# Two-layer edge-weighted graph convolution on scalar and vector node features

A Trainium2 kernel in raw Bass, and a series of changes to it. Each change is traced through the code, then its result is given.

A setup block normalises the node rows in `X` into `H`, applies the first node linear maps, stores the mapped rows as a table in DRAM and prepares the edge window offsets in `place_i`. `edge_passes(layer)` then runs 116 groups of seven 128-edge tiles per pass: Pool gathers source rows into four slots of `g`, TensorE and ScalarE form the edge weights in layer 0, VectorE builds the selection matrix `sel` and, in layer 0, the products, and TensorE sums the selected rows into `sums`. VectorE turns each sum into `turned`, `lin2` maps four groups at once into `lin_ps`, and `accumulate` adds each result into a 32-node window of `acc`. Between the two edge passes a block applies the gate, adds the result into `X`, normalises again, stores the second table and adds `H` into `X`; a last block adds the second layer's output and writes it out. Semaphores whose counts keep rising over groups and passes, through `f = q + it`, order the engines.

## The inputs

The reference program's inputs, by name, type and shape:

~~~text
x: float32 [3125, 160]
src: int32 [103125]
dst: int32 [103125]
edge_attr_4: float32 [103125, 4]
edge_attr_64: float32 [103125, 64]
node_vec1: float32 [3125, 1]
L0_gnn_lin1_ws: float32 [64, 64]
L0_gnn_lin1_wv: float32 [32, 32]
L0_gnn_fc_w1: float32 [64, 64]
L0_gnn_fc_w2: float32 [64, 224]
L0_gnn_sc_ws: float32 [64, 96]
L0_gnn_sc_wv: float32 [32, 32]
L0_gnn_lin2_ws: float32 [96, 96]
L0_gnn_lin2_wv: float32 [128, 32]
L1_gnn_W1: float32 [64, 64]
L1_gnn_W2: float32 [32, 64]
L1_gnn_W3: float32 [64, 32]
L1_gnn_W4: float32 [32, 32]
L1_gnn_W5: float32 [32, 32]
L1_gnn_Ws: float32 [64, 64]
L1_gnn_Wv: float32 [32, 32]
~~~

## The kernel

This version passes the check below. Parts that the changes do not touch are left out, as marked.

~~~python
import numpy as np
from contextlib import ExitStack
import concourse.bass as bass
from concourse import mybir
F32 = mybir.dt.float32
I32 = mybir.dt.int32
ALU = mybir.AluOpType
ACT = mybir.ActivationFunctionType
AXX = mybir.AxisListType.X
RMAX = bass.bass_isa.ReduceOp.max
P = 128
N = 3125
E = 103125
NT = -(-N // P)
NPAD = NT * P
S_CH, V_CH = 64, 32
VC = 3 * V_CH
D = S_CH + VC
W_N = 2 * S_CH + 3 * V_CH
S_OUT = 96
PRE = S_OUT + VC
MSG = 2 * S_CH + 3 * VC
TILES = 7
CHUNKS = ((0, 4), (4, 7))
GROUP = TILES * P
UNROLL = 4
GROUPS = -(-E // GROUP)
ITERS = GROUPS // UNROLL
assert GROUPS == ITERS * UNROLL
E_PAD = GROUPS * GROUP
REAL = -(-E // P) - (GROUPS - 1) * TILES
TOP, LOW = (0, 1, 4, 5), (2, 3, 6)
HID = len(TOP) * P
HALVES = 2
PAIR = UNROLL // HALVES
WIN = 32
ACC_W = NPAD + WIN
EPS = 1e-5
C_W1, C_W3, C_W4, C_W5, C_W2 = 0, S_CH, S_CH + VC, S_CH + 2 * VC, S_CH + 3 * VC
SUM_N = (MSG - C_W4, D)
PLANES = tuple(n // WIN for n in SUM_N)
S_ALL, V_ALL = S_OUT + S_CH, 2 * VC
REACH = [(0, S_OUT), (0, S_OUT), (0, PRE)] + [(S_OUT, PRE)] * 5
assert S_OUT == VC
ROWS = (S_OUT, D // 2)
PLANES_OF = (((0, 1, 2), (2, 3, 4, 5, 6, 7)), (tuple(range(PLANES[1])),) * 2)
BATCH = 5
ROOTS = 3
def build(nc, x, node_vec, src_idx, dst_idx, edge_sh, edge_feat, ident, iota, lin_sc, lin_sc_scale,
          fc1, fc2, big0, big0_scale, l1_pair, l1_pair_scale, l1_out, l1_out_scale, out):
    table = [nc.dram_tensor(f"node_table_{l}", (NPAD, D), F32, kind="Internal").ap() for l in range(2)]
# ... lines 52 to 55 left out
    with ctx:
        def sb(name, shape, dt=F32, scope=ctx):
            return scope.enter_context(nc.sbuf_tensor(name, shape, dt))
        def sem(name):
            return ctx.enter_context(nc.semaphore(name))
        acc = [sb(f"acc{l}", [ROWS[l], 2, ACC_W]) for l in range(2)]
        X = sb("X", [P, NT, D])
# ... lines 63 to 85 left out
        def load_feat(sp, chunk, h):
            sp.dma_start(feat[:, h, :], edge_feat[bass.ds(chunk, 1), :, :].rearrange("a p c -> (a p) c")).then_inc(feat_in[h], 16)
        def spread(dve, tiles, n, done, ready):
            for t in tiles:
                last = nc.vector.bn_stats(stats[:, t, :], X[:, t, :])
            last.then_inc(done, 1)
            dve.wait_ge(done, n + 1)
            aggregated(tiles, ready)
        def aggregated(tiles, ready):
            for t in tiles:
                last = nc.vector.bn_aggr(mean_var[:, t, :], stats[:, t, :])
            last.then_inc(ready, 1)
        def root(tiles, ready):
            nc.scalar.activation(rstd[:, tiles[0]:tiles[-1] + 1], mean_var[:, tiles[0]:tiles[-1] + 1, 1], ACT.Sqrt,
                                 bias=eps_col[:, 0:1]).then_inc(ready, 1)
        def normalise(H, t):
            return nc.vector.tensor_scalar(H[:, t, :], X[:, t, :], mean_var[:, t, 0:1], rstd[:, t:t + 1],
                                           ALU.subtract, ALU.mult)
        def windows(then):
            wide = [P, GROUPS, TILES]
            then(nc.vector.tensor_tensor(rel[:].rearrange("p (g t) -> p g t", t=TILES),
                                         dst[:].rearrange("p (g t) -> p g t", t=TILES),
                                         first[:].unsqueeze(2).to_broadcast(wide), ALU.subtract))
            then(nc.vector.tensor_copy(place[:], first[0:1, :]))
            then(nc.vector.tensor_copy(place_i[:], place[:]))
        with ExitStack() as st:
            H = sb("h0", [P, NT, D], scope=st)
# ... lines 113 to 127 left out
            tp = st.enter_context(nc.psum_tensor("tp", [P, 2, 2, 256], F32))
            mm = st.enter_context(nc.psum_tensor("mm", [P, 4, 512], F32))
            cp = st.enter_context(nc.psum_tensor("cp", [P, 2, 512], F32))
            BANKS, LAG, MID = 4, 3, 10
# ... lines 132 to 159 left out
            with nc.Block() as block:
                @block.sync
                def _(sp):
                    for b, tiles in enumerate(batches):
                        sp.dma_start(X[:, tiles[0]:tiles[-1] + 1, :], x_v[:, tiles[0]:tiles[-1] + 1, :]).then_inc(x_in[b], 16)
                        if b == 0:
                            sp.dma_start(a_col[:], node_vec).then_inc(lin_in, 16)
                    sp.dma_start(dst[:], dst_idx).then_inc(dst_in, 16)
                    sp.dma_start(pair, l1_pair).then_inc(w_in, 16)
                    sp.dma_start(pair_k, l1_pair_scale).then_inc(w_in, 16)
                    sp.dma_start(wout[:], l1_out).then_inc(w_in, 16)
                    sp.dma_start(wout_k[:], l1_out_scale).then_inc(w_in, 16)
                    sp.dma_start(big0_sb[:], big0).then_inc(w_in, 16)
                    sp.dma_start(big_k, big0_scale).then_inc(w_in, 16)
                    sp.dma_start(iota_sb[:], iota).then_inc(edges_in, 16)
                    sp.dma_start(fc1_sb[:], fc1).then_inc(edges_in, 16)
                    sp.dma_start(fc2_sb[:], fc2).then_inc(edges_in, 16)
                    sp.dma_start(sh[:], edge_sh).then_inc(edges_in, 16)
                    sp.dma_start(src[:], src_idx).then_inc(src_in, 16)
                    for h in range(HALVES):
                        load_feat(sp, h, h)
                    for b, tiles in enumerate(batches):
                        at = slice(tiles[0], tiles[-1] + 1)
                        sp.wait_ge(rows_ready, tiles[-1] + 1)
                        sp.dma_start(table_v[0][:, at, :], H[:, at, :]).then_inc(rows_out, 16)
                    sp.wait_ge(rows_out, 16 * len(batches))
                    sp.wait_ge(edges_in, 64)
                    sp.wait_ge(src_in, 16)
                @block.gpsimd
                def _(pool):
                    nc.gpsimd.memset(acc[1][:], 0.0).then_inc(acc_clear, 1)
                    nc.gpsimd.memset(acc[0][:, :, NPAD:ACC_W], 0.0).then_inc(acc_clear, 1)
                    pool.wait_ge(w_in, 6 * 16)
                    nc.gpsimd.tensor_tensor(big0_sb[:], big0_sb[:], big_k, ALU.mult).then_inc(big0_ready, 1)
                    pool.wait_ge(least_ready, 1)
                    nc.gpsimd.partition_all_reduce(both[:].rearrange("p a g -> p (a g)"),
                                                   least[:].rearrange("p a g -> p (a g)"), P, RMAX).then_inc(both_ready, 1)
                    pool.wait_ge(windows_set, 1)
                    pool.wait_ge(big0_ready, 1)
                    pool.wait_ge(acc_clear, 2)
                @block.vector
                def _(dve):
                    n = [0]
                    def then(ins):
                        n[0] += 1
                        ins.then_inc(setup_step, 1)
                        dve.wait_ge(setup_step, n[0])
                    nc.vector.memset(eps_col[:], EPS).then_inc(eps_set, 1)
                    def spread_batch(b):
                        dve.wait_ge(x_in[b], 16)
                        spread(dve, batches[b], b, stats_step, var_ready)
# ... lines 211 to 214 left out
                    for t in range(NT + LAG):
# ... lines 216 to 251 left out
                        if t == MID + 9:
                            windows(then)
                            nc.vector.tensor_copy(place_i[:], place[:]).then_inc(windows_set, 1)
                @block.scalar
                def _(act):
                    act.dma_start(lin[:], lin_sc).then_inc(lin_in, 16)
                    act.dma_start(lin_k[:], lin_sc_scale).then_inc(lin_in, 16)
                    act.dma_start(ident_sb[:], ident).then_inc(lin_in, 16)
                    act.wait_ge(eps_set, 1)
                    def root_batch(b):
                        act.wait_ge(var_ready, b + 1)
                        root(batches[b], root_ready)
                    root_batch(0)
                    root_batch(1)
                    for t in range(NT + LAG):
                        if t < NT:
                            act.wait_ge(hT_turned, t + 1)
                            if t >= 2:
                                act.wait_ge(lin_done, t - 1)
                            nc.scalar.activation(hT[:, t % 2, :, :], tp[:, t % 2, :, 0:P], ACT.Relu).then_inc(hT_ready, 1)
                        if t >= LAG:
                            u = t - LAG
                            act.wait_ge(rows_ready, u + 1)
                            got = mm[0:S_OUT, u % BANKS, D:D + 2 * P].rearrange("p (r n) -> p r n", r=2)
                            nc.scalar.activation(acc[0][:, :, u * P:(u + 1) * P], got, ACT.Copy).then_inc(sc_ready, 1)
                        if t % BATCH == 3 and t // BATCH + 2 < len(batches):
                            root_batch(t // BATCH + 2)
                        if t == MID:
                            for m in range(PLANES[1]):
                                act.wait_ge(comp_done, m + 1)
                                nc.scalar.activation(big1_sb[:, m, :], cp[:, m % 2, 0:D], ACT.Copy).then_inc(comp_copied, 1)
                @block.tensor
                def _(pe):
                    pe.wait_ge(lin_ready, 1)
                    for t in range(NT + 1):
                        if t < NT:
                            pe.wait_ge(h0_ready, t + 1)
                            if t >= 2:
                                pe.wait_ge(hT_ready, t - 1)
                            nc.tensor.transpose(tp[:, t % 2, 0, 0:P], H[:, t, 0:P], ident_sb[:])
                            nc.tensor.transpose(tp[:, t % 2, 1, 0:P], H[:, t, D - P:D], ident_sb[:]).then_inc(hT_turned, 1)
                        if t >= 1:
                            u = t - 1
                            pe.wait_ge(hT_ready, u + 1)
                            if u >= BANKS:
                                pe.wait_ge(rows_ready, u - BANKS + 1)
                                pe.wait_ge(sc_ready, u - BANKS + 1)
                            to = mm[:, u % BANKS, :]
                            for c, (rows, cols) in enumerate(((slice(S_OUT, S_ALL), slice(0, S_CH)),
                                                              (slice(S_ALL, S_ALL + VC), slice(S_CH, D)))):
                                nc.tensor.matmul(to[:, cols], hT[:, u % 2, c, :], lin[:, rows], start=True, stop=True)
                            for c, rows in enumerate((slice(0, S_OUT), slice(S_ALL + VC, S_ALL + V_ALL))):
                                last = nc.tensor.matmul(to[0:S_OUT, D + c * P:D + (c + 1) * P], lin[:, rows], hT[:, u % 2, c, :],
                                                        start=True, stop=True)
                            last.then_inc(lin_done, 1)
                        if t == MID:
                            pe.wait_ge(weights_ready, 1)
                            for m in range(PLANES[1]):
                                if m >= 2:
                                    pe.wait_ge(comp_copied, m - 1)
                                for c in range(2):
                                    last = nc.tensor.matmul(cp[:, m % 2, 0:D], pair[:, 2 * m + c, :], wout[:, c, :],
                                                            start=(c == 0), stop=(c == 1))
                                last.then_inc(comp_done, 1)
        def edge_passes(layer):
            L = f"l{layer}_"
            own_weights = layer == 0
            width, planes, rows_out, big = SUM_N[layer], PLANES[layer], ROWS[layer], (big0_sb, big1_sb)[layer]
            with ExitStack() as st:
                g = sb(L + "g", [P, UNROLL, TILES, D], scope=st)
                hot = sb(L + "hot", [P, 2, TILES, WIN], scope=st)
                sel = sb(L + "sel", [P, 2, TILES, 4 * WIN], scope=st)
                turned = sb(L + "turned", [P, UNROLL, planes, WIN], scope=st)
                sums = st.enter_context(nc.psum_tensor(L + "sums", [P, 2, 512], F32))
                lin_ps = st.enter_context(nc.psum_tensor(L + "lin_ps", [P, 2, 256], F32))
                if own_weights:
                    hid = sb(L + "hid", [P, 2, HID], scope=st)
                    prod = sb(L + "prod", [P, 2, TILES, MSG], scope=st)
                    hid_ps = st.enter_context(nc.psum_tensor(L + "hid_ps", [P, HID], F32))
                    w_ps = st.enter_context(nc.psum_tensor(L + "w_ps", [P, 2, 4, 256], F32))
                gathered = [sem(L + f"gathered{u}") for u in range(UNROLL)]
                hid_done = sem(L + "hid_done")
                silu_done = sem(L + "silu_done")
                w_done = sem(L + "w_done")
                prod_done = sem(L + "prod_done")
                hot_done = sem(L + "hot_done")
                sel_done = sem(L + "sel_done")
                agg_done = sem(L + "agg_done")
                turn_done = sem(L + "turn_done")
                lin2_done = sem(L + "lin2_done")
                acc_done = sem(L + "acc_done")
                gather_begun = sem(L + "gather_begun")
                pass_left = sem(L + "pass_left")
                def passes(eng):
                    total = eng.value_load(turns_i[0:1, 2:3], min_val=ITERS, max_val=ITERS * (-(-N // WIN)))
                    return eng.Fori(0, total, ITERS)
                def pass_over(eng, q):
                    end = eng.snap(UNROLL * q + GROUPS)
                    eng.wait_ge(acc_done, end)
                    eng.sem_inc(pass_left, 1)
                def stages(eng, q, stage, last):
                    for s in range(UNROLL):
                        stage(q, 0, s, s)
                    with eng.Fori(1, ITERS - 1) as it:
                        f = eng.snap(q + it)
                        for o in range(UNROLL):
                            stage(f, it, o, None)
                    f = eng.snap(q + (ITERS - 1))
                    for s in range(GROUPS - UNROLL, last):
                        stage(f, ITERS - 1, s - (GROUPS - UNROLL), s)
                with nc.Block() as block:
                    @block.sync
                    def _(sp):
                        with passes(sp) as q:
                            if own_weights:
                                with sp.Fori(0, ITERS - 1) as it:
                                    f = sp.snap(q + it)
                                    for h in range(HALVES):
                                        chunk = sp.snap(HALVES * it + (HALVES + h))
                                        used = sp.snap(UNROLL * f + (h + 1) * PAIR)
                                        sp.wait_ge(hid_done, used)
                                        load_feat(sp, chunk, h)
                                f = sp.snap(q + (ITERS - 1))
                                for h in range(HALVES):
                                    used = sp.snap(UNROLL * f + (h + 1) * PAIR)
                                    sp.wait_ge(hid_done, used)
                                    load_feat(sp, h, h)
                                pass_over(sp, q)
                                end = sp.snap(16 * f + 32)
                                for h in range(HALVES):
                                    sp.wait_ge(feat_in[h], end)
                                sp.sem_inc(pass_left, 1)
                    @block.gpsimd
                    def _(pool):
                        def gather(f, it, u):
                            if it:
                                used = pool.snap((2 if own_weights else 1) * (UNROLL * f + (u + 1 - UNROLL)))
                                pool.wait_ge(prod_done if own_weights else agg_done, used)
                                pool.sem_inc(gather_begun, 1)
                            tiles = TILES if UNROLL * it + u < GROUPS - 1 else REAL
                            for j in range(tiles):
                                at = TILES * (UNROLL * it + u) + j
                                nc.gpsimd.indirect_dma_start(
                                    out=g[:, u, j, :], out_offset=None, in_=table[layer],
                                    in_offset=bass.IndirectOffsetOnAxis(ap=src[:, at:at + 1], axis=0),
                                ).then_inc(gathered[u], 16)
                            if tiles < TILES:
                                nc.gpsimd.dma_start(g[0:1, u, TILES - 1, :], table[layer][0:1, :]).then_inc(gathered[u], 16 * (TILES - tiles))
                        with passes(pool) as q:
                            for it in range(ITERS):
                                f = pool.snap(q + it)
                                for u in range(UNROLL):
                                    gather(f, it, u)
                            pass_over(pool, q)
                    @block.scalar
                    def _(act):
                        def silu(f, o, s):
                            act.wait_ge(hid_done, UNROLL * f + (o + 1))
                            if s is None or s >= 2:
                                act.wait_ge(w_done, 2 * UNROLL * f + (2 * o - 2))
                            nc.scalar.activation(hid[:, o % 2, :], hid_ps[:], ACT.Silu,
                                                 scale=float(S_CH) ** -0.5).then_inc(silu_done, 1)
                        def stage(f, it, o, s):
                            if s == 0:
                                silu(f, 0, 0)
                            if s is None or s + 1 < GROUPS:
                                silu(f, o + 1, None if s is None else s + 1)
                        if own_weights:
                            with passes(act) as q:
                                stages(act, q, stage, GROUPS - 1)
                                pass_over(act, q)
                    @block.vector
                    def _(dve):
                        def select(f, it, o, s):
                            if s is None or s >= 2:
                                dve.wait_ge(agg_done, UNROLL * f + (o - 1))
                            at = bass.ds(UNROLL * TILES * it + TILES * o, TILES)
                            nc.vector.tensor_tensor(hot[:, o % 2, :, :], iota_sb[:].unsqueeze(1).to_broadcast([P, TILES, WIN]),
                                                    rel[:, at].unsqueeze(2).to_broadcast([P, TILES, WIN]),
                                                    ALU.is_equal).then_inc(hot_done, 1)
                            dve.wait_ge(hot_done, UNROLL * f + (o + 1))
                            nc.vector.tensor_tensor(sel[:, o % 2, :, :].rearrange("p t (k n) -> p t k n", k=4),
                                                    hot[:, o % 2, :, :].unsqueeze(2).to_broadcast([P, TILES, 4, WIN]),
                                                    sh[:, at, :].unsqueeze(3).to_broadcast([P, TILES, 4, WIN]),
                                                    ALU.mult).then_inc(sel_done, 1)
                        def products(f, o, h):
                            u = o % UNROLL
                            dve.wait_ge(w_done, 2 * UNROLL * f + (2 * o + h + 1))
                            if h == 0:
                                dve.wait_ge(gathered[u], 16 * TILES * f + 16 * TILES * (o // UNROLL + 1))
                            a, b = CHUNKS[h]
                            n = b - a
                            w = w_ps[:, h, 0:n, :]
                            rows = g[:, u, a:b, :]
                            to = prod[:, o % 2, a:b, :]
                            s_cols = to[:, :, 0:S_CH]
                            both = bass.AP(s_cols.tensor, s_cols.offset,
                                           [*s_cols.ap[0:2], [C_W2 - C_W1, 2], s_cols.ap[2]])
                            for j in range(3):
                                nc.vector.tensor_tensor(
                                    to[:, :, C_W3 + j * VC:C_W3 + (j + 1) * VC].rearrange("p t (i c) -> p t i c", i=3),
                                    w[:, :, 2 * S_CH + j * V_CH:2 * S_CH + (j + 1) * V_CH].unsqueeze(2).to_broadcast([P, n, 3, V_CH]),
                                    rows[:, :, S_CH:D].rearrange("p t (i c) -> p t i c", i=3),
                                    ALU.mult)
                            nc.vector.tensor_tensor(
                                both,
                                w[:, :, 0:2 * S_CH].rearrange("p t (j c) -> p t j c", j=2),
                                rows[:, :, 0:S_CH].unsqueeze(2).to_broadcast([P, n, 2, S_CH]),
                                ALU.mult).then_inc(prod_done, 1)
                        def turn(f, o, s):
                            dve.wait_ge(agg_done, UNROLL * f + (o + 1))
                            if o % UNROLL == 0 and s != 0:
                                dve.wait_ge(lin2_done, f)
                            nc.vector.transpose(turned[:, o % UNROLL, :, :].rearrange("p c n -> p (c n)"),
                                                sums[:, o % 2, 0:width]).then_inc(turn_done, 1)
                        def accumulate(f, it, o, end):
                            at = it if end else it - 1
                            base = dve.value_load(place_i[0:1, bass.ds(UNROLL * at + o, 1)], min_val=0, max_val=NPAD)
                            if o == 0:
                                dve.wait_ge(lin2_done, f + end)
                            else:
                                dve.wait_ge(acc_done, UNROLL * f + (o if end else o - UNROLL))
                            to = acc[layer][:, :, bass.ds(base, WIN)]
                            nc.vector.tensor_tensor(to, to, lin_ps[0:rows_out, :, o * WIN:(o + 1) * WIN], ALU.add).then_inc(acc_done, 1)
                        def stage(f, it, o, s):
                            if s is None or s < GROUPS:
                                select(f, it, o, s)
                                if own_weights:
                                    products(f, o, 0)
                                    products(f, o, 1)
                            if s is None or 1 <= s <= GROUPS:
                                turn(f, o - 1, None if s is None else s - 1)
                            if o % UNROLL >= 2 and (s is None or s >= UNROLL):
                                for c in range(2):
                                    accumulate(f, it, 2 * (o % UNROLL - 2) + c, 1 if o >= UNROLL else 0)
                        with passes(dve) as q:
                            stages(dve, q, stage, GROUPS + 4)
                            pass_over(dve, q)
                            nc.vector.tensor_scalar(rel[:], rel[:], float(WIN), None, ALU.subtract)
                            nc.vector.tensor_scalar(place[:], place[:], float(WIN), float(NPAD), ALU.add, ALU.min)
                            dve.drain()
                            nc.vector.tensor_copy(place_i[:], place[:])
                            dve.drain()
                    @block.tensor
                    def _(pe):
                        def hidden(f, o, s):
                            half, within = divmod(o % UNROLL, PAIR)
                            if within == 0:
                                pe.wait_ge(feat_in[half], 16 * f + 16 * (o // UNROLL + 1))
                            if s != 0:
                                pe.wait_ge(silu_done, UNROLL * f + o)
                            nc.tensor.matmul(hid_ps[:], fc1_sb[:], feat[:, half, within * HID:(within + 1) * HID],
                                             start=True, stop=True).then_inc(hid_done, 1)
                        def edge_weights(f, o, h, s):
# ... lines 506 to 510 left out
                            for j in range(2):
                                for part, k in ((TOP, 0), (LOW, 1)):
                                    if 2 * h + j < len(part):
                                        at = slice(k * S_CH, (k + 1) * S_CH)
                                        last = nc.tensor.matmul(w_ps[:, h, part[2 * h + j] - a, 0:W_N],
                                                                hid[at, o % 2, (2 * h + j) * P:(2 * h + j + 1) * P], fc2_sb[at, :],
                                                                tile_position=(k * S_CH, 0), start=True, stop=True)
                            last.then_inc(w_done, 1)
                        def aggregate(f, o, s):
                            pe.wait_ge(sel_done, UNROLL * f + (o + 1))
                            if s is None or s >= 2:
                                pe.wait_ge(turn_done, UNROLL * f + (o - 1))
                            if not own_weights:
                                pe.wait_ge(gathered[o % UNROLL], 16 * TILES * f + 16 * TILES * (o // UNROLL + 1))
                            for j in range(TILES):
                                if own_weights and j in (a for a, b in CHUNKS):
                                    pe.wait_ge(prod_done, 2 * UNROLL * f + (2 * o + (1 if j else 0) + 1))
                                first_last = dict(start=(j == 0), stop=(j == TILES - 1))
                                if own_weights:
                                    for k in range(4):
                                        c = C_W4 if k else C_W1
                                        at = slice(k * WIN, (k + 1) * WIN)
                                        last = nc.tensor.matmul(sums[at, o % 2, 0:width], sel[:, o % 2, j, at],
                                                                prod[:, o % 2, j, c:c + width],
                                                                tile_position=(0, k * WIN), **first_last)
                                else:
                                    last = nc.tensor.matmul(sums[:, o % 2, 0:D], sel[:, o % 2, j, :],
                                                            g[:, o % UNROLL, j, :], **first_last)
                            last.then_inc(agg_done, 1)
                        def lin2(f, end):
                            pe.wait_ge(turn_done, UNROLL * f + UNROLL * end)
                            for r in range(2):
                                of = PLANES_OF[layer][r]
                                for m in of:
                                    last = nc.tensor.matmul(lin_ps[0:rows_out, r, 0:UNROLL * WIN].rearrange("p (u n) -> p u n", n=WIN),
                                                            big[:, m, r * rows_out:(r + 1) * rows_out], turned[:, :, m, :],
                                                            start=(m == of[0]), stop=(m == of[-1]))
                            last.then_inc(lin2_done, 1)
                        def stage(f, it, o, s):
                            before = None if s is None else s - 1
                            if own_weights:
                                if s == 0:
                                    hidden(f, 0, 0)
                                if s is None or s < GROUPS:
                                    edge_weights(f, o, 0, s)
                                    edge_weights(f, o, 1, s)
                                if s is None or s + 1 < GROUPS:
                                    hidden(f, o + 1, None if s is None else s + 1)
                                if s is None or 1 <= s <= GROUPS:
                                    aggregate(f, o - 1, before)
                            else:
                                if s is None or s < GROUPS:
                                    aggregate(f, o, s)
                            if o % UNROLL == 1 and (s is None or s >= UNROLL):
                                lin2(f, 1 if o >= UNROLL else 0)
                        with passes(pe) as q:
                            stages(pe, q, stage, GROUPS + 2)
                            pass_over(pe, q)
        edge_passes(0)
        with ExitStack() as st:
            H = sb("h1", [P, NT, D], scope=st)
            sig = sb("sig", [P, 2, S_OUT], scope=st)
            val = sb("val", [P, 2, D], scope=st)
            node_ps = st.enter_context(nc.psum_tensor("node_ps0", [P, 4, 512], F32))
            node_done = sem("node0_done")
# ... lines 576 to 585 left out
            win_step = sem("win_step")
            added = sem("added")
            BANKS = 4
            edges = [round(NT * b / ROOTS) for b in range(ROOTS + 1)]
            batches = [range(a, b) for a, b in zip(edges, edges[1:])]
            parts = [(batches[b][0], (batches[b][0] + batches[b][-1] + 1) // 2, batches[b][-1] + 1) for b in range(ROOTS)]
            parts = [[slice(a, b), slice(b, c)] for a, b, c in parts]
            with nc.Block() as block:
                @block.tensor
                def _(pe):
                    for t in range(NT):
                        if t >= BANKS:
                            pe.wait_ge(val_ready, t - BANKS + 1)
                        for r in range(2):
                            last = nc.tensor.transpose(node_ps[:, t % BANKS, r * S_OUT:(r + 1) * S_OUT], acc[0][:, r, t * P:(t + 1) * P],
                                                       ident_sb[0:S_OUT, 0:S_OUT])
                        last.then_inc(node_done, 1)
                @block.vector
                def _(dve):
                    n = [0]
                    def then(ins):
                        n[0] += 1
                        ins.then_inc(win_step, 1)
                        dve.wait_ge(win_step, n[0])
                    def norm(b, c):
                        if c == 0:
                            dve.wait_ge(root_ready1, b + 1)
                            cols = rstd[:, batches[b][0]:batches[b][-1] + 1]
                            nc.vector.reciprocal(cols, cols).then_inc(rstd_ready1, 1)
                            dve.wait_ge(rstd_ready1, b + 1)
                        for t in range(parts[b][c].start, parts[b][c].stop):
                            last = normalise(H, t)
                        last.then_inc(norm_ready, 1)
                    windows(then)
                    for t in range(NT + 2):
                        if 1 <= t <= NT:
                            u = t - 1
                            pre = node_ps[:, u % BANKS, :]
                            dve.wait_ge(node_done, u + 1)
                            dve.wait_ge(sig_ready, u + 1)
                            nc.vector.scalar_tensor_tensor(out=val[:, u % 2, 0:S_CH], in0=pre[:, 0:S_CH],
                                                           scalar=a_col[:, u:u + 1], in1=sig[:, u % 2, 0:S_CH],
                                                           op0=ALU.mult, op1=ALU.mult)
                            nc.vector.scalar_tensor_tensor(
                                out=val[:, u % 2, S_CH:D].rearrange("p (c i) -> p c i", i=3),
                                in0=pre[:, S_OUT:PRE].rearrange("p (c i) -> p c i", i=3), scalar=a_col[:, u:u + 1],
                                in1=sig[:, u % 2, S_CH:S_OUT].unsqueeze(2).to_broadcast([P, V_CH, 3]),
                                op0=ALU.mult, op1=ALU.mult).then_inc(val_ready, 1)
                            dve.wait_ge(val_ready, u + 1)
                            nc.vector.tensor_tensor(X[:, u, :], X[:, u, :], val[:, u % 2, :], ALU.add).then_inc(x_ready, 1)
                        if t >= 2:
                            u = t - 2
                            b = [u in tiles for tiles in batches].index(True)
                            at = u - batches[b][0]
                            dve.wait_ge(x_ready, u + 1)
                            nc.vector.bn_stats(stats[:, u, :], X[:, u, :]).then_inc(stats_step1, 1)
                            if u == batches[b][-1]:
                                dve.wait_ge(stats_step1, u + 1)
                                aggregated(batches[b], var_ready1)
                            if b >= 1 and at in (2, 4):
                                norm(b - 1, at // 2 - 1)
                    norm(ROOTS - 1, 0)
                    norm(ROOTS - 1, 1)
                    dve.wait_ge(h1_ready, 2 * ROOTS)
                    rows = parts[-1][1]
                    nc.vector.tensor_tensor(X[:, rows, :], X[:, rows, :], H[:, rows, :], ALU.add).then_inc(added, 1)
                @block.scalar
                def _(act):
                    def finish(b, c):
                        act.wait_ge(norm_ready, 2 * b + c + 1)
                        rows = H[:, parts[b][c], :]
                        nc.scalar.activation(rows, rows, ACT.Relu).then_inc(h1_ready, 1)
                    for t in range(NT):
                        act.wait_ge(node_done, t + 1)
                        if t >= 2:
                            act.wait_ge(val_ready, t - 1)
                        nc.scalar.activation(sig[:, t % 2, :], node_ps[:, t % BANKS, 0:S_OUT], ACT.Sigmoid,
                                             scale=a_col[:, t:t + 1]).then_inc(sig_ready, 1)
                        b = [t in tiles for tiles in batches].index(True)
                        at = t - batches[b][0]
                        if b >= 1 and at == 1:
                            act.wait_ge(var_ready1, b)
                            root(batches[b - 1], root_ready1)
                        if b >= 1 and at in (5, 7):
                            finish(b - 1, (at - 5) // 2)
                    act.wait_ge(var_ready1, ROOTS)
                    root(batches[-1], root_ready1)
                    finish(ROOTS - 1, 0)
                    finish(ROOTS - 1, 1)
                @block.gpsimd
                def _(pool):
                    for n in range(2 * ROOTS - 1):
                        pool.wait_ge(h1_ready, n + 1)
                        rows = parts[n // 2][n % 2]
                        nc.gpsimd.tensor_tensor(X[:, rows, :], X[:, rows, :], H[:, rows, :], ALU.add).then_inc(added, 1)
                    pool.wait_ge(added, 2 * ROOTS)
                @block.sync
                def _(sp):
                    for n in range(2 * ROOTS):
                        rows = parts[n // 2][n % 2]
                        sp.wait_ge(h1_ready, n + 1)
                        sp.dma_start(table_v[1][:, rows, :], H[:, rows, :]).then_inc(table_out, 16)
                    sp.wait_ge(table_out, 32 * ROOTS)
        edge_passes(1)
        with ExitStack() as st:
            node_ps = st.enter_context(nc.psum_tensor("node_ps1", [P, 2, 512], F32))
            node_done = sem("node1_done")
            y_ready = sem("y_ready")
            y_out = sem("y_out")
            with nc.Block() as block:
                @block.tensor
                def _(pe):
                    for t in range(NT):
                        if t >= 2:
                            pe.wait_ge(y_ready, t - 1)
                        for r in range(2):
                            last = nc.tensor.transpose(node_ps[:, t % 2, r * ROWS[1]:(r + 1) * ROWS[1]], acc[1][:, r, t * P:(t + 1) * P],
                                                       ident_sb[0:ROWS[1], 0:ROWS[1]])
                        last.then_inc(node_done, 1)
                @block.vector
                def _(dve):
                    for t in range(NT):
                        dve.wait_ge(node_done, t + 1)
                        nc.vector.scalar_tensor_tensor(out=X[:, t, :], in0=node_ps[:, t % 2, 0:D], scalar=0.0,
                                                       in1=X[:, t, :], op0=ALU.max, op1=ALU.add).then_inc(y_ready, 1)
                @block.sync
                def _(sp):
                    for t in range(0, NT, 5):
                        sp.wait_ge(y_ready, t + 5)
                        sp.dma_start(out_v[:, t:t + 5, :], X[:, t:t + 5, :]).then_inc(y_out, 16)
                    sp.wait_ge(y_out, 16 * (NT // 5))
# ... lines 717 to 757 left out
def _node_weights(lin_s, lin_v, sc_s, sc_v):
    to = np.zeros((P, S_ALL + V_ALL), np.float32)
    to[0:S_CH, 0:S_ALL] = np.concatenate([sc_s, lin_s], 1)
    for i in range(3):
        to[P - VC + i:P:3, S_ALL + i * V_CH:S_ALL + (i + 1) * V_CH] = lin_v
        to[P - VC + i:P:3, S_ALL + VC + i:S_ALL + V_ALL:3] = sc_v
    return to
def _block_rows(full):
    c = np.zeros((P, 2, full.shape[1]), np.float32)
    c[:, 0] = full[0:P]
    c[0:D - P, 1] = full[P:D]
    return c
def _square(s, v):
    full = np.zeros((D, s.shape[1] + 3 * v.shape[1]), np.float32)
    full[0:S_CH, 0:s.shape[1]] = s
    for i in range(3):
        full[S_CH + i:D:3, s.shape[1] + i::3] = v
    return full
def _ones(value, *shape):
    return np.full(shape, value, np.float32)
def kernel(x, src, dst, edge_attr_4, edge_attr_64, node_vec1, L0_gnn_lin1_ws, L0_gnn_lin1_wv, L0_gnn_fc_w1,
# ... lines 779 to 782 left out
    A = lambda v: np.asarray(v)
    def pad(v, n, mode="constant"):
        v = A(v)
        return np.pad(v, [(0, n - v.shape[0])] + [(0, 0)] * (v.ndim - 1), mode=mode)
# ... lines 787 to 808 left out
    arrays = {
# ... lines 810 to 816 left out
        "iota": np.tile(np.arange(WIN, dtype=np.float32), (P, 1)),
# ... lines 818 to 830 left out
    args = [nc.dram_tensor(n + "_dram", v.shape, mybir.dt.from_np(v.dtype), kind="ExternalInput").ap()
            for n, v in arrays.items()]
    out = nc.dram_tensor("out_dram", (NPAD, D), F32, kind="ExternalOutput").ap()
# ... lines 834 to 837 left out
~~~

## The check

Each version is built for the chip and then run in the instruction-level simulator with its race detector on. The run must end, and the outputs must be finite and agree with the reference within bounds. A version can fail by a data race (a PSUM bank conflict among them), a semaphore race, a deadlock, NaN or inf, wrong values, a read of memory that it has not written, or a refusal by the build. The simulator fills memory that was never written with NaN and refuses most reads of bytes that still belong to an earlier tile.

## Change 1, to the kernel above

~~~diff
--- before.py
+++ after.py
@@ -340,7 +340,6 @@
                 turn_done = sem(L + "turn_done")
                 lin2_done = sem(L + "lin2_done")
                 acc_done = sem(L + "acc_done")
-                gather_begun = sem(L + "gather_begun")
                 pass_left = sem(L + "pass_left")
                 def passes(eng):
                     total = eng.value_load(turns_i[0:1, 2:3], min_val=ITERS, max_val=ITERS * (-(-N // WIN)))
@@ -387,7 +386,6 @@
                             if it:
                                 used = pool.snap((2 if own_weights else 1) * (UNROLL * f + (u + 1 - UNROLL)))
                                 pool.wait_ge(prod_done if own_weights else agg_done, used)
-                                pool.sem_inc(gather_begun, 1)
                             tiles = TILES if UNROLL * it + u < GROUPS - 1 else REAL
                             for j in range(tiles):
                                 at = TILES * (UNROLL * it + u) + j
@@ -466,10 +464,10 @@
                                                 sums[:, o % 2, 0:width]).then_inc(turn_done, 1)
                         def accumulate(f, it, o, end):
                             at = it if end else it - 1
-                            base = dve.value_load(place_i[0:1, bass.ds(UNROLL * at + o, 1)], min_val=0, max_val=NPAD)
                             if o == 0:
                                 dve.wait_ge(lin2_done, f + end)
-                            else:
+                            base = dve.value_load(place_i[0:1, bass.ds(UNROLL * at + o, 1)], min_val=0, max_val=NPAD)
+                            if o:
                                 dve.wait_ge(acc_done, UNROLL * f + (o if end else o - UNROLL))
                             to = acc[layer][:, :, bass.ds(base, WIN)]
                             nc.vector.tensor_tensor(to, to, lin_ps[0:rows_out, :, o * WIN:(o + 1) * WIN], ALU.add).then_inc(acc_done, 1)
~~~

The semaphore `gather_begun` and the increment of it in `gather` are removed, and in `accumulate` the load of `base` from `place_i` now comes after the wait on `lin2_done` when `o` is 0. Two things are to be checked: whether every refill of `g` still follows the last read of that slot, and whether `base` still holds the current pass's window offset when `acc` is updated.

In layer 0 `products` reads `g[:, u, a:b, :]` in two halves, and each half ends with `then_inc(prod_done, 1)`. The previous user of slot `u` is the group four earlier, whose second half brings `prod_done` to 2 * (4f + u - 3), the value of `used`. In layer 1 `aggregate` reads `g` and adds 1 to `agg_done` per group, so `used` is 4f + u - 3. The Trainium skill, "DMA: Bandwidth & Descriptors", states that a semaphore wait happens on the issuing sequencer before dispatch, so the gathers stay behind `pool.wait_ge`. The removed increment stood after that wait. At `it` = 0 of a later pass, `pass_over` has already held Pool until all 116 updates of the pass before, and so its reads.

`place_i` is written by `windows(then)` before the passes and by `nc.vector.tensor_copy(place_i[:], place[:])` after `pass_over`, followed by `dve.drain()`. The loads stand between these writes in the same vector program. `lin2_done` counts runs of `lin2`, which write `lin_ps`, so the entry `UNROLL * at + o` is the same on either side of that wait, and `base` is still set before `to` uses it.

Verdict: it passes the check.

Result: the version passed the check.

## Change 2, to the kernel above

This one passes the check and is taken as given; a later change starts from it.

~~~diff
--- before.py
+++ after.py
@@ -334,6 +334,8 @@
                 silu_done = sem(L + "silu_done")
                 w_done = sem(L + "w_done")
                 prod_done = sem(L + "prod_done")
+                steps_set = sem(L + "steps_set")
+                lin2_copied = sem(L + "lin2_copied")
                 hot_done = sem(L + "hot_done")
                 sel_done = sem(L + "sel_done")
                 agg_done = sem(L + "agg_done")
~~~

## Change 3, on top of change 1

~~~diff
--- before.py
+++ after.py
@@ -676,7 +676,7 @@
                         pool.wait_ge(h1_ready, n + 1)
                         rows = parts[n // 2][n % 2]
                         nc.gpsimd.tensor_tensor(X[:, rows, :], X[:, rows, :], H[:, rows, :], ALU.add).then_inc(added, 1)
-                    pool.wait_ge(added, 2 * ROOTS)
+                    pool.wait_ge(added, 2 * ROOTS - 1)
                 @block.sync
                 def _(sp):
                     for n in range(2 * ROOTS):
~~~

The last wait of the `gpsimd` block between the two edge passes now asks for `2 * ROOTS - 1` counts of `added` instead of `2 * ROOTS`. Two things are to be checked: whether all additions into `X` by both engines are complete and ordered before the final block reads `X`, and whether every read of `H` is finished before its bytes are reused in `edge_passes(1)`.

`added` receives six increments in this block. Pool makes five, one for each `n` from 0 to 4, and the vector engine makes one after `dve.wait_ge(h1_ready, 2 * ROOTS)`. Pool's fifth addition covers tiles 17 to 20 of `X` and waits for `h1_ready` >= 5; the vector engine's covers tiles 21 to 24 and waits for 6. Neither waits for the other.

`pool.wait_ge(added, 2 * ROOTS - 1)` asks for 5, and two sets of increments reach 5. One is Pool's five, with the vector engine's addition still open. The other is Pool's first four and the vector engine's one, with Pool's fifth issued but not complete. The wait therefore does not establish that `X` is complete.

The same two additions read `H`, whose scope closes after this block. `edge_passes(1)` then opens `g`, and Pool's gathers at `it` = 0 carry no wait of their own. When the wait on `added` passes, the read of `H` for tiles 17 to 20 or for 21 to 24 may be unfinished, and the count does not tell which: this is a semaphore race at that wait.

Verdict: it fails with a semaphore race.

Result: the version failed with a semaphore race.

~~~text
SemaphoreRace: Pool (I-5762) waits for semaphore $161 added >= 5, which can be met by Pool (I-5734) (incremented it to 1), Pool (I-5736) (incremented it to 2), Pool (I-5738) (incremented it to 3), Pool (I-5740) (incremented it to 4), Pool (I-5742) (incremented it to 5) and also by Pool (I-5734) (incremented it to 1), Pool (I-5736) (incremented it to 2), Pool (I-5738) (incremented it to 3), Pool (I-5740) (incremented it to 4), DVE (I-5637) (incremented it to 6): on hardware the wait may pass after either.
~~~

## Change 4, on top of change 2

This one passes the check and is taken as given; a later change starts from it.

~~~diff
--- before.py
+++ after.py
@@ -335,7 +335,6 @@
                 w_done = sem(L + "w_done")
                 prod_done = sem(L + "prod_done")
                 steps_set = sem(L + "steps_set")
-                lin2_copied = sem(L + "lin2_copied")
                 hot_done = sem(L + "hot_done")
                 sel_done = sem(L + "sel_done")
                 agg_done = sem(L + "agg_done")
~~~

## Change 5, on top of change 1

~~~diff
--- before.py
+++ after.py
@@ -340,6 +340,7 @@
                 turn_done = sem(L + "turn_done")
                 lin2_done = sem(L + "lin2_done")
                 acc_done = sem(L + "acc_done")
+                gather_begun = sem(L + "gather_begun")
                 pass_left = sem(L + "pass_left")
                 def passes(eng):
                     total = eng.value_load(turns_i[0:1, 2:3], min_val=ITERS, max_val=ITERS * (-(-N // WIN)))
@@ -676,7 +677,7 @@
                         pool.wait_ge(h1_ready, n + 1)
                         rows = parts[n // 2][n % 2]
                         nc.gpsimd.tensor_tensor(X[:, rows, :], X[:, rows, :], H[:, rows, :], ALU.add).then_inc(added, 1)
-                    pool.wait_ge(added, 2 * ROOTS)
+                    pool.wait_ge(added, 2 * ROOTS - 1)
                 @block.sync
                 def _(sp):
                     for n in range(2 * ROOTS):
~~~

The semaphore `gather_begun` is declared again without any use, and the `gpsimd` block between the edge passes now waits for `2 * ROOTS - 1` counts of `added` instead of `2 * ROOTS`. Two things are to be checked: whether the semaphores opened through `ctx` still fit with `gather_begun` among them, and whether every addition from `H` into `X` is complete before later code reuses either buffer.

`edge_passes` again declares `gather_begun` beside the four of `gathered` and eleven others, 16 per call and 32 over the two calls. That is the same list as in the kernel above, against the 256 semaphores on the core, of which some are reserved. The declared one has no increment here, so it takes a number and affects no count. This place holds.

`added` is raised six times: by Pool for `n` = 0 to 4, and once by the vector engine for `parts[-1][1]`, tiles 21 to 24. The vector engine's addition waits for `h1_ready` >= 6, and Pool's fifth, tiles 17 to 20, waits for `h1_ready` >= 5; neither addition waits for the other. Pool's last wait now asks for `2 * ROOTS - 1` = 5. Five Pool additions meet it while the vector engine still reads `H` and writes `X`. Four Pool additions with the vector engine's one also meet it, while Pool's fifth has been issued and is not complete.

So one wait can be met by two different sets of increments, a semaphore race. When the wait passes, one addition from `H` into `X` may be unfinished.

Verdict: it fails with a semaphore race.

Result: the version failed with a semaphore race.

~~~text
SemaphoreRace: Pool (I-5762) waits for semaphore $162 added >= 5, which can be met by Pool (I-5734) (incremented it to 1), Pool (I-5736) (incremented it to 2), Pool (I-5738) (incremented it to 3), Pool (I-5740) (incremented it to 4), Pool (I-5742) (incremented it to 5) and also by Pool (I-5734) (incremented it to 1), Pool (I-5736) (incremented it to 2), Pool (I-5738) (incremented it to 3), Pool (I-5740) (incremented it to 4), DVE (I-5637) (incremented it to 6): on hardware the wait may pass after either.
~~~

## Change 6, on top of change 4

~~~diff
--- before.py
+++ after.py
@@ -319,11 +319,14 @@
             width, planes, rows_out, big = SUM_N[layer], PLANES[layer], ROWS[layer], (big0_sb, big1_sb)[layer]
             with ExitStack() as st:
                 g = sb(L + "g", [P, UNROLL, TILES, D], scope=st)
-                hot = sb(L + "hot", [P, 2, TILES, WIN], scope=st)
                 sel = sb(L + "sel", [P, 2, TILES, 4 * WIN], scope=st)
                 turned = sb(L + "turned", [P, UNROLL, planes, WIN], scope=st)
                 sums = st.enter_context(nc.psum_tensor(L + "sums", [P, 2, 512], F32))
-                lin_ps = st.enter_context(nc.psum_tensor(L + "lin_ps", [P, 2, 256], F32))
+                mixed = st.enter_context(nc.psum_tensor(L + "mixed", [P, 512], F32))
+                N_LIN, N_HOT = 2 * UNROLL * WIN, TILES * WIN
+                lin_ps = mixed[:, 0:N_LIN].rearrange("p (r n) -> p r n", r=2)
+                hot = mixed[:, N_LIN:N_LIN + N_HOT].rearrange("p (t n) -> p t n", n=WIN)
+                steps = mixed[:, N_LIN + N_HOT:N_LIN + N_HOT + WIN]
                 if own_weights:
                     hid = sb(L + "hid", [P, 2, HID], scope=st)
                     prod = sb(L + "prod", [P, 2, TILES, MSG], scope=st)
@@ -426,13 +429,15 @@
                         def select(f, it, o, s):
                             if s is None or s >= 2:
                                 dve.wait_ge(agg_done, UNROLL * f + (o - 1))
+                            if s != 0:
+                                dve.wait_ge(sel_done, UNROLL * f + o)
                             at = bass.ds(UNROLL * TILES * it + TILES * o, TILES)
-                            nc.vector.tensor_tensor(hot[:, o % 2, :, :], iota_sb[:].unsqueeze(1).to_broadcast([P, TILES, WIN]),
+                            nc.vector.tensor_tensor(hot, steps.unsqueeze(1).to_broadcast([P, TILES, WIN]),
                                                     rel[:, at].unsqueeze(2).to_broadcast([P, TILES, WIN]),
                                                     ALU.is_equal).then_inc(hot_done, 1)
                             dve.wait_ge(hot_done, UNROLL * f + (o + 1))
                             nc.vector.tensor_tensor(sel[:, o % 2, :, :].rearrange("p t (k n) -> p t k n", k=4),
-                                                    hot[:, o % 2, :, :].unsqueeze(2).to_broadcast([P, TILES, 4, WIN]),
+                                                    hot.unsqueeze(2).to_broadcast([P, TILES, 4, WIN]),
                                                     sh[:, at, :].unsqueeze(3).to_broadcast([P, TILES, 4, WIN]),
                                                     ALU.mult).then_inc(sel_done, 1)
                         def products(f, o, h):
@@ -485,6 +490,8 @@
                             if o % UNROLL >= 2 and (s is None or s >= UNROLL):
                                 for c in range(2):
                                     accumulate(f, it, 2 * (o % UNROLL - 2) + c, 1 if o >= UNROLL else 0)
+                        nc.vector.tensor_copy(steps, iota_sb[:]).then_inc(steps_set, 1)
+                        dve.wait_ge(steps_set, 1)
                         with passes(dve) as q:
                             stages(dve, q, stage, GROUPS + 4)
                             pass_over(dve, q)
@@ -543,7 +550,7 @@
                             for r in range(2):
                                 of = PLANES_OF[layer][r]
                                 for m in of:
-                                    last = nc.tensor.matmul(lin_ps[0:rows_out, r, 0:UNROLL * WIN].rearrange("p (u n) -> p u n", n=WIN),
+                                    last = nc.tensor.matmul(lin_ps[0:rows_out, r, :].rearrange("p (u n) -> p u n", n=WIN),
                                                             big[:, m, r * rows_out:(r + 1) * rows_out], turned[:, :, m, :],
                                                             start=(m == of[0]), stop=(m == of[-1]))
                             last.then_inc(lin2_done, 1)
~~~

The buffer `hot`, now single, and a copy of `iota_sb` named `steps` move into one PSUM tensor, `mixed`, together with `lin_ps`, and `select` gains a wait on `sel_done`. Two things are to be checked: whether `hot` and `steps` keep their values until `select` has read them, and whether the matmuls of `lin2` never access the bank of `mixed` while the vector engine does.

`mixed` is one bank of 512 fp32: `lin_ps` takes columns 0 to 255, `hot` 256 to 479 and `steps` 480 to 511. `lin2` writes only the first 256, and its `start` clears written-bits of the bank, not data. `steps` is written once, and the wait on `steps_set` stands before its first read; `hot` is rewritten only after `sel_done` reaches `UNROLL * f + o`, when its last reader is complete. As bytes, both keep their values.

Take `f` = 1 in layer 0. `lin2(f, 0)` waits for `turn_done` >= 4, and the fourth turn ends the vector engine's stage `o` = 0. The preceding `aggregate(f, 0)` needs `sel_done` >= 5 and `prod_done` >= 10, both raised before that turn. The vector engine goes on to `select` for `o` = 1, whose waits, `agg_done` >= 4 and `sel_done` >= 5, are met. Its multiplication reads `hot` while the first matmul of `lin2` writes `lin_ps`.

Both use one bank on partitions 0 to 95. The Trainium skill, "PSUM — Partial Sum Buffer", states that two engines there at once collide, even at disjoint columns, and that a colliding read returns wrong data.

Verdict: it fails with a data race.

Result: the version failed with a data race.

~~~text
PsumBankConflict: PSUM bank conflict (core 0): PE WRITE(l0_mixed) and the earlier DVE READ(l0_mixed) both use PSUM bank 2, partitions 0-31, and nothing orders them: the earlier instruction is DVE instruction #179 and engine PE is only synchronized with DVE instructions through #177. Two engines may not access one 2048-byte PSUM bank within the same 32-partition quadrant at the same time, reads included and whether or not their bytes overlap (here partitions 0-127 on DVE and 0-95 on PE): the bank is one single-ported RAM per partition and the hardware does not arbitrate. On trn2 the NEFF runs to completion and NRT reports TRAINIUM_NC_ERROR_TYPE_PSUM_COLLISION (NRT_EXEC_COMPLETED_WITH_ERR, code 1004), a colliding read can return corrupted data and a colliding Activation or DVE write is mostly dropped; measured for every pairing of a PE write, an Activation read or write and a DVE read or write in one block, clean across quadrants and across banks. Order the two with a semaphore wait, or put them on different banks. (neuron-cc's scheduler fences such pairs, in a pass concourse does not run; Tile serializes the accesses to each PSUM bank.)
[cut]
~~~
